# A change to a kernel

A Trainium2 kernel in raw Bass. Each change is traced through the code before it is run; then its result is given, and at the end why.

## The inputs

From the reference program:

~~~python
kernel_name = 'mk_seq_postln_d1_jaxref_r8_5413f3'
~~~

The reference program's inputs, by name, type and shape:

~~~text
L0_attn_x: float32 [4, 1024, 256]
L0_attn_Wq: float32 [256, 2048]
L0_attn_bq: float32 [2048]
L0_attn_Wk: float32 [256, 2048]
L0_attn_bk: float32 [2048]
L0_attn_Wv: float32 [256, 2048]
L0_attn_bv: float32 [2048]
L0_attn_Wo: float32 [2048, 256]
L0_attn_bo: float32 [256]
L0_ffn_w_gate: int8 [256, 1024]
L0_ffn_w_up: int8 [256, 1024]
L0_ffn_w_down: int8 [1024, 256]
L0_ffn_s_gate: float32 [1024]
L0_ffn_s_up: float32 [1024]
L0_ffn_s_down: float32 [256]
~~~

## The kernel

This version passes the check below. Parts that the changes do not touch are left out, as marked.

~~~python
import numpy as np
import concourse.bass as bass
from concourse import mybir
F32, F32R, BF16, I8 = mybir.dt.float32, mybir.dt.float32r, mybir.dt.bfloat16, mybir.dt.int8
ACT, ALU, AX = mybir.ActivationFunctionType, mybir.AluOpType, mybir.AxisListType
B, N, DIM = 4, 1024, 256
H, D = 16, 128
P = 128
KT = DIM // P
NT = N // P
GQ = 512
TPG = GQ // P
HEADS = B * H
PAIRS = HEADS // 2
INTER = 1024
JT = INTER // P
FG = B * N // GQ
SCALE = D ** -0.5
EPS = 1e-5
MASKED = -1e38
WQKV = 3 * KT * P
def layer(nc, x_rows, x_cols, w_heads, bias_qk, bias_v, wo_heads, bias_o, wg8, wu8, wd8, s_gate, s_up,
          s_down, rope_cos, rope_sin, ident_in, mask_in, out):
    def sb(name, shape, dt=F32):
        return nc.alloc_sbuf_tensor(name, shape, dt)
    def pb(name, cols):
        return nc.alloc_psum_tensor(name, [P, cols], F32)
    def sem(name):
        return nc.alloc_semaphore(name)
    recip_d = nc.dram_tensor("recip_d", (2, GQ), F32).ap()
    attn_d = nc.dram_tensor("attn_d", (B, P, NT, DIM), F32).ap()
    xT = sb("xT", [P, 2, KT, N], F32R)
    x_raw = sb("x_raw", [P, KT, N])
# ... lines 34 to 36 left out
    W = [sb(f"W{s}", [P, 2, 2, KT, P], F32R) for s in "AB"]
    WV = sb("WV", [P, 2, KT, 2, P], F32R)
    WO = sb("WO", [P, 2, 2, DIM], F32R)
    QK = [sb(f"QK{s}", [P, 2, 2, N], F32R) for s in "AB"]
    V = [sb(f"V{s}", [P, 2, NT, 2 * P], F32R) for s in "AB"]
    OT = [sb(f"OT{s}", [P, 2, N], F32R) for s in "AB"]
# ... lines 43 to 46 left out
    cos_t = sb("cos_t", [P, N])
    sin_t = sb("sin_t", [P, N])
    proj = sb("proj", [P, 2, GQ])
    swap = sb("swap", [P, 2, GQ])
    rot = sb("rot", [P, 4, GQ])
    norm_o = sb("norm_o", [P, 2, GQ])
# ... lines 53 to 59 stand in the diff
    bv_t = sb("bv_t", [P, H])
    neg_max = sb("neg_max", [P, NT])
# ... lines 62 to 65 left out
    sg_t = sb("sg_t", [P, 2, JT])
    bo_b = sb("bo_b", [P, DIM])
    sd_b = sb("sd_b", [P, DIM])
    stats = sb("stats", [P, 2, TPG, 6])
    mv = sb("mv", [P, 2, TPG, 2])
    var_eps = sb("var_eps", [P, 2, TPG])
    rstd = sb("rstd", [P, 2, TPG])
    minus_half = sb("minus_half", [P, TPG])
    S = [pb("S0", N), pb("S1", N)]
# ... lines 75 to 85 stand in the diff
    scored, transposed, attended, chunked, v_made, wo_made = (
        sem(n) for n in ("scored", "transposed", "attended", "chunked", "v_made", "wo_made"))
    exped, pt_hi, chunk_sb, rot_hi, v_hi, o_hi = (
        sem(n) for n in ("exped", "pt_hi", "chunk_sb", "rot_hi", "v_hi", "o_hi"))
    maxed, pt_lo, cos_done, rot_done, v_lo, o_norm, recip_ok, added = (
        sem(n) for n in ("maxed", "pt_lo", "cos_done", "rot_done", "v_lo", "o_norm", "recip_ok", "added"))
    bias_at, bias_o_at, o_biased = sem("bias_at"), sem("bias_o_at"), sem("o_biased")
    sin_done, rot_lo, o_lo = (sem(n) for n in ("sin_done", "rot_lo", "o_lo"))
# ... lines 94 to 96 left out
    def n_scored(n, s):
        return 8 * n + (s + 1)
# ... lines 99 to 106 left out
    def n_four(m, c):
        return 4 * m + (c + 1)
# ... lines 109 to 112 left out
    def n_v(n, par, i):
        return 2 * n_pair(n, par) + (i + 1)
    def n_v_all(head, par):
        return 2 * head + (4 if par == 0 else 2)
# ... lines 117 to 122 left out
    def n_x(b, half):
        return b * 2 + (half + 1)
# ... lines 125 to 132 left out
    def halves(a, part, half):
        return (a if part is None else a[:, part])[:, :, half * GQ:(half + 1) * GQ]
    def n_group(n, g):
        return 2 * n + (g + 1)
    def n_made(n, i):
        return 2 * (n - 2) + (i + 1)
    def n_added(n, i):
        return 2 * (n - 2) + (4 + i + 1)
    def wait(e, s, value):
        if not (isinstance(value, int) and value <= 0):
            e.wait_ge(s, value)
    def n_has(n, project):
        return project and not (isinstance(n, int) and n + 2 >= HEADS)
    def w_piece(n, s):
        return s - (4 if isinstance(n, int) and n < 0 else 2)
    def output_of(n, par, s, out_proj):
# ... lines 149 to 159 stand in the diff
        return g, j, max(0, j - TPG * g) * P
    def sequence_timelines(e, run):
        def four(first, next_x=None):
# ... lines 163 to 183 left out
    ffn_w = [xT[:, a, :, :].rearrange("p t n -> p (t n)") for a in range(2)] + [free_v[0]]
    x1T = [t.rearrange("p (a t q) -> p a t q", a=2, t=KT)
           for t in (free_v[1], OT[0][:, :, :].rearrange("p a n -> p (a n)"))]
    fuse = [q[:, :, :, :].rearrange("p a b n -> p (a b n)").rearrange("p (a j q) -> p a j q", a=2, q=GQ)
            for q in QK]
# ... lines 189 to 196 stand in the diff
    normalised = (x1_done, y_done)
    xt_up, xt_hi, xt_lo, gate_up, silued, fused, fuse_hi, fuse_lo, downed, down_read = (
# ... lines 199 to 204 stand in the diff
            held = resid[:, g * TPG + t:g * TPG + t + count, :]
        elif g < 5:
            held = late_rows[0][:, (g - 2) * TPG + t:(g - 2) * TPG + t + count, :]
        elif g == 5:
            held = late_rows[1][:, t:t + count, :]
        else:
            held = resid[:, (g - 4) * TPG + t:(g - 4) * TPG + t + count, :]
# ... lines 212 to 225 stand in the diff
                             (sd_b[:, :], s_down.to_broadcast([P, DIM]))):
                sp.dma_start(dst, src).then_inc(consts_in, 16)
            def run(n, par, vb, own, prev, project, out_proj, next_x=None):
# ... lines 229 to 260 left out
            sp.wait_ge(transposed, n_step(HEADS, 7))
            sp.dma_start(late_rows[0][:, 0:NT, :], attn_d[1]).then_inc(late_in, 16)
# ... lines 263 to 284 stand in the diff
                        nc.gpsimd.tensor_tensor(norm_o[:, g, :], norm_o[:, g, :],
                                                bias_o_m[:, q:q + 1].to_broadcast([P, GQ]),
                                                ALU.add).then_inc(o_biased, 1)
# ... lines 288 to 290 left out
                    if project and 1 <= s < 5:
                        c = s - 1
                        pool.wait_ge(swapped[c % 2], 32 * (2 * m + (c // 2 + 1)))
# ... lines 294 to 309 stand in the diff
                        q = QK[1 - par]
                        nc.gpsimd.tensor_tensor(q[:, c % 2, 1, half], rot[:, c, :],
# ... lines 312 to 314 left out
                        w_low(n + 2, par, w_piece(n, s))
                    if par == 0 and s == 1 and own and makes_v(n):
# ... lines 317 to 327 stand in the diff
            nc.gpsimd.memset(minus_half[:, :], -0.5).then_inc(half_in, 1)
            pool.wait_ge(half_in, 1)
            def inverse_root(w, g):
                pool.wait_ge(eps_in[w], g + 1)
# ... lines 332 to 350 stand in the diff
            act.dma_start(w_raw[:, :, :, :], qk_part(w_heads[0])).then_inc(W_in, 16)
            act.dma_start(wv_raw[:, :, :, :], v_part(w_heads[0:2])).then_inc(WV_in, 16)
# ... lines 353 to 364 left out
            def projection_bias(m, buf):
                nc.scalar.copy(bias_m[:, buf, :], bqk[:, :, head_column(m)].rearrange("p b h -> p (b h)")
                               ).then_inc(bias_at, 1)
# ... lines 368 to 376 left out
            def load_wv(n):
# ... lines 378 to 381 left out
                act.dma_start(wv_raw[:, :, :, :], v_part(src)).then_inc(WV_in, 16)
            w_high(0, 0, 0)
# ... lines 384 to 394 stand in the diff
                    if s < 4:
                        if own:
# ... lines 397 to 412 left out
                    if i is not None:
# ... lines 414 to 423 stand in the diff
                        act.wait_ge(o_norm, n_group(n - 1, g))
                        act.wait_ge(bias_o_at, n)
                        if not isinstance(n, int) or n > 2:
# ... lines 427 to 435 stand in the diff
                        act.wait_ge(rot_done, n_four(m, c))
                        copy(QK[nxt][:, c % 2, 0, half], rot[:, c, :]).then_inc(rot_hi, 1)
# ... lines 438 to 450 left out
                    if next_x is not None and par == 0 and s == 0:
                        act.wait_ge(added, n_added(n - (H - 2), 3))
                        act.dma_start(attn_d[bass.ds((next_x + 2) & 3, 1)].rearrange("b p t c -> (b p) t c"),
                                      half_resid(next_x)).then_inc(attn_out, 16)
                    if next_x is not None and par == 1 and s == 3:
# ... lines 456 to 465 stand in the diff
                        wait(act, WO_lo, (n - 1) >> 1)
                        pair = (n - 1) >> 1
                        src = wo_heads[pair % (H // 2)] if isinstance(n, int) else \
                            wo_heads[bass.ds(pair & (H // 2 - 1), 1), :, :].rearrange("b p n -> (b p) n")
                        act.dma_start(wo_raw[:, :, :], src.rearrange("p (h c) -> p h c", h=2)).then_inc(WO_in, 16)
                    if s == 7 and par == 1 and own:
# ... lines 472 to 477 stand in the diff
                wait(act, attended, n_step(n, k) - 2)
                copy(PT[:, k % 2, 0, c0:], TP[k % 2][:, c0:]).then_inc(pt_hi, 1)
# ... lines 480 to 486 left out
            def chunk_out(m, m_par, c):
# ... lines 488 to 490 left out
                nc.scalar.activation(proj[:, c % 2, :], S[c % 2][:, GQ:], ACT.Identity,
                                     bias=bias_m[:, m_par, c % 2:c % 2 + 1],
                                     scale=SCALE if c % 2 == 0 else 1.0).then_inc(chunk_sb, 1)
            def ffn_weights(piece):
                i, cols = piece // 2, slice((piece % 2) * INTER, (piece % 2 + 1) * INTER)
# ... lines 496 to 528 stand in the diff
                dve.wait_ge(x_hi, half + 1)
                sub(halves(xT, 1, half), halves(x_raw, None, half), halves(xT, 0, half).bitcast(F32)
                    ).then_inc(x_lo, 1)
                if half == 0:
                    dve.wait_ge(w_hi, 2)
# ... lines 534 to 552 stand in the diff
                        if s == 1:
# ... lines 554 to 563 stand in the diff
                    if prev and s in (0, 4):
# ... lines 565 to 574 left out
                    i = v_group(n, par, s)
# ... lines 576 to 585 stand in the diff
                        rotate_cos(s, m)
                    if s < 4 and prev:
# ... lines 588 to 597 stand in the diff
                wait(dve, exped, n_scored(n - 1, s))
                dve.nop(nofuse=True)
                nc.vector.tensor_tensor_reduce(row_view(prob[g][:, prob_at[g][i]:prob_at[g][i] + cols], s),
                                               score_view(S[s % 2], s), row_view(mask_row[:, N - cols:], s),
                                               -1.0, -MASKED, ALU.add, ALU.min,
                                               neg_max[:, s:s + 1]).then_inc(maxed, 1)
            def probs_lo(n, k):
                g, j, c0 = step(k)
# ... lines 606 to 612 stand in the diff
                    at = ((n - 2) // H % 2) * NT + 2 * i
                    into = resid[:, at:at + 2, :]
                else:
                    into = resid[:, bass.ds((((n - 2) >> 4) & 1) * NT + 2 * i, 2), :]
# ... lines 617 to 623 stand in the diff
                wait(dve, rot_lo, n_four(m - 1, c))
                nc.vector.tensor_tensor(rot[:, c, :], proj[:, c % 2, :], cos_t[:, half],
# ... lines 626 to 630 left out
            def ffn_down_weights():
                dve.wait_ge(w8_in, 48)
                dve.wait_ge(attended, n_step(HEADS - 1, 7))
                nc.vector.tensor_copy(ffn_w[2], w8[:, 2, :]).then_inc(w_ready, 1)
            def by_two(x):
                return x.unsqueeze(1).to_broadcast([P, 2, DIM])
            def moments(w, g):
                for t in range(TPG):
                    dve.wait_ge(summed[w], 2 * g + (t // 2 + 1))
                    wait(dve, averaged[w], TPG * g)
                    dve.nop(nofuse=True)
                    nc.vector.bn_stats(stats[:, w, t, :], rows(g, t)).then_inc(measured[w], 1)
                for t in range(TPG):
                    dve.wait_ge(measured[w], TPG * g + (t + 1))
                    wait(dve, normalised[w], TPG * g)
                    dve.nop(nofuse=True)
                    nc.vector.bn_aggr(mv[:, w, t, :], stats[:, w, t, :]).then_inc(averaged[w], 1)
                dve.wait_ge(averaged[w], TPG * g + TPG)
                wait(dve, powed[w], g)
                nc.vector.tensor_scalar(var_eps[:, w, :], mv[:, w, :, 1], EPS, None, ALU.add).then_inc(eps_in[w], 1)
            def normalise(w, g):
                dve.wait_ge(powed[w], g + 1)
                for t in range(TPG):
                    nc.vector.tensor_scalar(rows(g, t), rows(g, t), mv[:, w, t, 0:1], rstd[:, w, t:t + 1],
                                            ALU.subtract, ALU.mult).then_inc(normalised[w], 1)
            def first_sums(g):
                if g == 2:
                    dve.wait_ge(late_in, 48)
                if g == FG - 2:
                    dve.wait_ge(added, n_added(HEADS, 3))
                for pair in range(2):
                    two = rows(g, 2 * pair, 2)
                    nc.vector.tensor_tensor(two.rearrange("p (a c) -> p a c", a=2), two.rearrange(
                        "p (a c) -> p a c", a=2), by_two(bo_b[:, :]), ALU.add).then_inc(summed[0], 1)
            def down_scaled(g):
                for pair in range(2):
                    dve.wait_ge(downed, 8 * g + JT)
# ... lines 668 to 713 stand in the diff
            def run(n, par, vb, own, prev, project, out_proj, next_x=None):
                m, nxt = n + 1, 1 - par
# ... lines 716 to 753 left out
                def chunk(c):
# ... lines 755 to 763 left out
                    for i, (pw, px) in enumerate(((0, 0), (0, 1), (1, 0))):
                        for t in range(KT):
                            last = mm(S[c % 2][:, GQ:], W[nxt][:, c % 2, pw, t, :], xT[:, px, t, half],
# ... lines 767 to 773 stand in the diff
                    for t2 in range(2):
# ... lines 775 to 781 stand in the diff
                def output_read(s):
# ... lines 783 to 785 left out
                def output(s, nn, i):
                    if i == 0:
                        pe.wait_ge(WO_lo, nn >> 1)
                    pe.wait_ge(o_lo, n_group(nn - 1, i // 2))
                    if project:
                        pe.wait_ge(chunk_sb, n_four(m, s - 1))
                    pe.wait_ge(added, n_added(nn, i - 1))
                    for tile in range(2):
# ... lines 794 to 800 stand in the diff
                    if own:
# ... lines 802 to 812 left out
                    elif prev and s < 4:
                        attend(n, 2 * s - 2, nxt, before)
# ... lines 815 to 880 stand in the diff
    f = np.concatenate([f, f], axis=1).T.astype(np.float64)
# ... lines 882 to 923 left out
~~~

## The check

Each version is built for the chip and then run in the instruction-level simulator with its race detector on. The run must end, and the outputs must be finite and agree with the reference within bounds. A version can fail by a data race, a semaphore race, a deadlock, NaN or inf, wrong values, a read of memory that it has not written, or a refusal by the build. The simulator fills memory that was never written with NaN and refuses most reads of bytes that still belong to an earlier tile.

## Change 1, to the kernel above

~~~diff
--- before.py
+++ after.py
@@ -53,7 +53,6 @@
     recip_b = sb("recip_b", [P, 2, GQ])
     ident = sb("ident", [P, P])
     mask_row = sb("mask_row", [P, N], BF16)
-    zeros = sb("zeros", [P, GQ], BF16)
     bqk = sb("bqk", [P, 2, H])
     bias_m = sb("bias_m", [P, 2, 2])
     bias_o_m = sb("bias_o_m", [P, 2])
@@ -75,11 +74,14 @@
     TP = [pb("TP0", GQ), pb("TP1", GQ)]
     O = pb("O", GQ)
     PJ = pb("PJ", GQ)
-    v_psum = PJ[:, :].rearrange("p (t c) -> p t c", t=2)
+    def v_psum(n, i):
+        bank = (PJ, O, TP[0], TP[1])[i] if n < 0 else PJ
+        return bank[:, :].rearrange("p (t c) -> p t c", t=2)
     consts_in, resid_in, consts_ready = (sem(n) for n in ("consts_in", "resid_in", "consts_ready"))
     W_in, x_first, x_in = sem("W_in"), sem("x_first"), sem("x_in")
     WV_in, wv_hi, wv_lo = sem("WV_in"), sem("wv_hi"), sem("wv_lo")
     attn_out, attn_in, late_in = sem("attn_out"), sem("attn_in"), sem("late_in")
+    bias_in, half_downed = sem("bias_in"), sem("half_downed")
     WO_in = sem("WO_in")
     w_hi, w_lo, WO_hi, WO_lo = (sem(n) for n in ("w_hi", "w_lo", "WO_hi", "WO_lo"))
     x_hi, x_lo = sem("x_hi"), sem("x_lo")
@@ -149,11 +151,13 @@
         if not out_proj:
             return None
         if par == 0:
-            slots = {2: 0, 3: 1, 6: 2, 7: 3} if isinstance(n, int) and n == HEADS else {2: 0, 3: 1}
+            slots = {2: 0, 3: 1}
         else:
             slots = {1: 2, 2: 3}
         return (n - par, slots[s]) if s in slots else None
-    def output_bank(s):
+    def output_bank(n, s):
+        if n == HEADS:
+            return (PJ if s < 4 else TP[s % 2])[:, :]
         return S[(s + 1) % 2][:, GQ:]
     def step(k):
         g, j = (1, k) if k < 8 else (0, k - 8)
@@ -189,8 +193,7 @@
     fuse_f, silu = proj, swap
     down_s = norm_o[:, :, :].rearrange("p b (t c) -> p b t c", c=DIM)
     down_psum = [x[:, :].rearrange("p (t c) -> p t c", c=DIM) for x in (O, PJ)]
-    x1 = rot[:, :, 0:DIM]
-    w8_in, w_ready, half_in, x1_in = (sem(n) for n in ("w8_in", "w_ready", "half_in", "x1_in"))
+    w8_in, w_ready, half_in = (sem(n) for n in ("w8_in", "w_ready", "half_in"))
     summed, measured, averaged, eps_in, powed = (
         [sem(f"{n}{w}") for w in (1, 2)] for n in ("summed", "measured", "averaged", "eps_in", "powed"))
     x1_done, y_done, out_done = (sem(n) for n in ("x1_done", "y_done", "out_done"))
@@ -199,6 +202,12 @@
         sem(n) for n in ("xt_up", "xt_hi", "xt_lo", "gate_up", "silued", "fused", "fuse_hi", "fuse_lo", "downed",
                          "down_read"))
     DOWN_AFTER = {0: [-2], 1: [-1], 2: [], 3: [0, 1], 4: [2], 5: [3], 6: [4], 7: [5]}
+    BESIDE = 5
+    DOWN_AFTER_FIRST = {5: [0, 1], 6: [2, 3], 7: [4, 5]}
+    def turn_at(g):
+        return 6 if g == 0 else 4
+    def turned(g, t):
+        return PJ[:, :] if g == 0 else TP[t][:, :]
     late_rows = [p[:, 0:tiles * DIM].rearrange("p (t c) -> p t c", c=DIM) for p, tiles in ((prob[1], 12), (prob[0], 4))]
     def rows(g, t, count=1):
         if g < 2:
@@ -212,14 +221,16 @@
         return held.rearrange("p a c -> p (a c)")
     def groups(run):
         for g in range(FG):
-            run(g, g % 2, g == 0, g < FG - 1)
+            for j in range(BESIDE if g == 0 else 0, JT):
+                run(g, g % 2, g == 0, g < FG - 1, j)
     with nc.Block() as block:
         @block.sync
         def _(sp):
+            sp.dma_start(bqk[:, :, :], bias_qk).then_inc(bias_in, 16)
             for half, loaded in ((0, x_first), (1, x_in)):
                 sp.dma_start(halves(x_raw, None, half), x_cols[0][:, :, half * GQ:(half + 1) * GQ].rearrange(
                     "t p n -> p t n")).then_inc(loaded, 16)
-            for dst, src in ((bqk[:, :, :], bias_qk), (cos_t[:, :], rope_cos), (sin_t[:, :], rope_sin),
+            for dst, src in ((cos_t[:, :], rope_cos), (sin_t[:, :], rope_sin),
                              (ident[:, :], ident_in), (rot[:, 0, 0:P], mask_in), (bv_t[:, :], bias_v),
                              (sg_t[:, 0, :], s_gate), (sg_t[:, 1, :], s_up),
                              (bo_b[:, :], bias_o.to_broadcast([P, DIM])),
@@ -263,22 +274,24 @@
             sp.dma_start(late_rows[0][:, NT:NT + TPG, :], attn_d[2][:, 0:TPG, :]).then_inc(late_in, 16)
             sp.dma_start(late_rows[1], attn_d[2][:, TPG:NT, :]).then_inc(late_in, 16)
             out_v = out.rearrange("(g t p) c -> g p t c", t=TPG, p=P)
-            for g in range(FG):
-                sp.wait_ge(y_done, 4 * g + 4)
-                sp.dma_start(out_v[g], rows(g, 0, TPG).rearrange("p (t c) -> p t c", c=DIM)).then_inc(out_done, 16)
-            sp.wait_ge(out_done, 16 * FG)
+            pieces = [(g, 0, TPG) for g in range(FG - 1)] + [(FG - 1, 0, 2), (FG - 1, 2, 2)]
+            for g, t, tiles in pieces:
+                sp.wait_ge(y_done, TPG * g + t + tiles)
+                sp.dma_start(out_v[g][:, t:t + tiles, :], rows(g, t, tiles).rearrange("p (t c) -> p t c", c=DIM)
+                             ).then_inc(out_done, 16)
+            sp.wait_ge(out_done, 16 * (FG + 1))
         @block.gpsimd
         def _(pool):
             def run(n, par, vb, own, prev, project, out_proj, next_x=None):
                 m = n + 1
                 for s in range(8):
-                    if isinstance(n, int) and n == HEADS - 1 and s == 2:
+                    if n == HEADS - 2 and s == 2:
                         inverse_root(0, 0)
                     if prev and par == 0 and s == 0:
                         pool.wait_ge(WO_hi, n >> 1)
                         nc.gpsimd.tensor_tensor(WO[:, :, 1, :], wo_raw[:, :, :], WO[:, :, 0, :].bitcast(F32),
                                                 ALU.subtract).then_inc(WO_lo, 1)
-                    if prev and s in (1, 7):
+                    if prev and s in (1, 5 if n == HEADS else 7):
                         g = s // 4
                         q, o = (1 - par) , slice(g * GQ, (g + 1) * GQ)
                         pool.wait_ge(o_hi, n_group(n - 1, g))
@@ -294,16 +307,12 @@
                         half = slice((c // 2) * GQ, (c // 2 + 1) * GQ)
                         nc.gpsimd.tensor_tensor(swap[:, c % 2, :], swap[:, c % 2, :], sin_t[:, half],
                                                 ALU.mult).then_inc(sin_done, 1)
-                        pool.wait_ge(sin_done, n_four(m, c))
-                        pool.wait_ge(cos_done, n_four(m, c))
-                        nc.gpsimd.tensor_tensor(rot[:, c, :], rot[:, c, :], swap[:, c % 2, :],
-                                                ALU.add).then_inc(rot_done, 1)
-                    if next_x is not None and par == 0 and s in (2, 5):
-                        half = s // 4
-                        pool.wait_ge(x_hi, n_x(next_x, half))
-                        nc.gpsimd.tensor_tensor(halves(xT, 1, half), halves(x_raw, None, half),
-                                                halves(xT, 0, half).bitcast(F32), ALU.subtract).then_inc(x_lo, 1)
-                    if project and 3 <= s < 7:
+                        if n >= 0:
+                            pool.wait_ge(sin_done, n_four(m, c))
+                            pool.wait_ge(cos_done, n_four(m, c))
+                            nc.gpsimd.tensor_tensor(rot[:, c, :], rot[:, c, :], swap[:, c % 2, :],
+                                                    ALU.add).then_inc(rot_done, 1)
+                    if project and 3 <= s < 7 and n >= 0:
                         c = s - 3
                         pool.wait_ge(rot_hi, n_four(m, c))
                         half = slice((c // 2) * GQ, (c // 2 + 1) * GQ)
@@ -317,11 +326,13 @@
                         pool.wait_ge(wv_hi, (n >> 1) + 2)
                         nc.gpsimd.tensor_tensor(by_head(1), wv_raw[:, :, :, :], by_head(0).bitcast(F32),
                                                 ALU.subtract).then_inc(wv_lo, 1)
+                    if n == HEADS and s < BESIDE:
+                        group(0, 0, True, True, s)
             def w_low(m, buf, q):
                 pool.wait_ge(w_hi, n_w(m, q))
                 nc.gpsimd.tensor_tensor(W[buf][:, q, 1, :, :], w_raw[:, q, :, :],
                                         W[buf][:, q, 0, :, :].bitcast(F32), ALU.subtract).then_inc(w_lo, 1)
-            pool.wait_ge(consts_in, 16 * 10)
+            pool.wait_ge(consts_in, 16 * 9)
             pool.wait_ge(w_lo, 2)
             pool.wait_ge(wv_lo, 1)
             pool.wait_ge(x_lo, 2)
@@ -332,19 +343,23 @@
                 wait(pool, normalised[w], TPG * g)
                 nc.gpsimd.tensor_tensor(rstd[:, w, :], var_eps[:, w, :], minus_half[:, :], ALU.pow
                                         ).then_inc(powed[w], 1)
+            def group(g, par, first, more, j):
+                pool.wait_ge(fuse_hi, 8 * g + (j + 1))
+                nc.gpsimd.tensor_tensor(fuse[j % 2][:, 1, j // 2, :], fuse_f[:, j % 2, :],
+                                        fuse[j % 2][:, 0, j // 2, :].bitcast(F32),
+                                        ALU.subtract).then_inc(fuse_lo, 1)
+                if more and j == 1:
+                    inverse_root(0, g + 1)
+                if not first and j == 4:
+                    inverse_root(1, g - 1)
             sequence_timelines(pool, run)
-            def group(g, par, first, more):
-                for j in range(JT):
-                    pool.wait_ge(fuse_hi, 8 * g + (j + 1))
-                    nc.gpsimd.tensor_tensor(fuse[j % 2][:, 1, j // 2, :], fuse_f[:, j % 2, :],
-                                            fuse[j % 2][:, 0, j // 2, :].bitcast(F32),
-                                            ALU.subtract).then_inc(fuse_lo, 1)
-                    if more and j == 1:
-                        inverse_root(0, g + 1)
-                    if not first and j == 4:
-                        inverse_root(1, g - 1)
             groups(group)
-            inverse_root(1, FG - 1)
+            pool.wait_ge(y_done, TPG * (FG - 1))
+            for half in range(2):
+                two = slice(2 * half, 2 * half + 2)
+                pool.wait_ge(eps_in[1], FG + half)
+                nc.gpsimd.tensor_tensor(rstd[:, 1, two], var_eps[:, 1, two], minus_half[:, two], ALU.pow
+                                        ).then_inc(powed[1], 1)
         @block.scalar
         def _(act):
             copy = lambda o, i: nc.scalar.activation(o, i, ACT.Copy)
@@ -384,11 +399,11 @@
             x_high(0, 0)
             w_high(0, 0, 1)
             wv_high(0)
+            act.wait_ge(consts_ready, 1)
+            projection_bias(0, 0)
             x_high(0, 1)
             load_w(1)
             load_wv(-2)
-            act.wait_ge(consts_ready, 1)
-            projection_bias(0, 0)
             def run(n, par, vb, own, prev, project, out_proj, next_x=None):
                 m, nxt = n + 1, 1 - par
                 for s in range(8):
@@ -414,10 +429,7 @@
                         act.wait_ge(v_made, n_v(n, par, i))
                         if par == 0:
                             wait(act, attended, n_step(n, 7))
-                        copy(V[1 - vb][:, 0, 2 * i:2 * i + 2, :], v_psum).then_inc(v_hi, 1)
-                    if isinstance(n, int) and n == HEADS and s == 4:
-                        for t in range(TPG):
-                            fixed_x1(0, t)
+                        copy(V[1 - vb][:, 0, 2 * i:2 * i + 2, :], v_psum(n, i)).then_inc(v_hi, 1)
                     if prev and s in (0, 4):
                         g = s // 4
                         o = slice(g * GQ, (g + 1) * GQ)
@@ -427,9 +439,8 @@
                             act.wait_ge(added, n_added(n, -1) if par == 0 else n_added(n - 1, 2 * g + 1))
                         nc.scalar.activation(OT[nxt][:, 0, o], norm_o[:, g, :], ACT.Identity,
                                              bias=bias_o_m[:, nxt:nxt + 1]).then_inc(o_hi, 1)
-                    if isinstance(n, int) and n == HEADS and s == 5:
-                        for t in range(KT):
-                            x1T_high(0, 0, t)
+                    if n == HEADS - 2 and s in (5, 7):
+                        x1T_high(0, 0, s // 7)
                     if project and 3 <= s < 7:
                         c = s - 3
                         half = slice((c // 2) * GQ, (c // 2 + 1) * GQ)
@@ -456,10 +467,10 @@
                         act.wait_ge(attn_out, next_x * 16)
                         act.dma_start(half_resid(next_x), x_rows[bass.ds(next_x, 1)].rearrange("b p t c -> (b p) t c")
                                       ).then_inc(resid_in, 16)
-                    if isinstance(n, int) and n == HEADS - 2 and s == 0:
+                    if n == HEADS - 8 and s == 0:
                         act.wait_ge(added, n_added(HEADS - H, 3))
                         act.dma_start(attn_d[B - 2], resid[:, 0:NT, :]).then_inc(attn_out, 16)
-                    if isinstance(n, int) and n == HEADS - 2 and s == 6:
+                    if n == HEADS - 6 and s == 6:
                         act.wait_ge(attn_out, 16 * B)
                         act.dma_start(resid[:, 0:NT, :], attn_d[0]).then_inc(attn_in, 16)
                     if s == 3 and par == 1 and own:
@@ -472,6 +483,8 @@
                         wait(act, wo_made, 2 * (n - 1))
                         act.wait_ge(WO_in, 8 * (n + 1))
                         copy(WO[:, :, 0, :], wo_raw[:, :, :]).then_inc(WO_hi, 1)
+                    if n == HEADS and s < BESIDE:
+                        group(0, 0, True, True, s)
             def probs_hi(n, k):
                 g, j, c0 = step(k)
                 act.wait_ge(transposed, n_step(n, k))
@@ -496,33 +509,27 @@
                 act.wait_ge(w8_in, 48)
                 act.wait_ge(chunked, n_four(HEADS - 1, 3))
                 copy(ffn_w[i][:, cols], w8[:, i, cols]).then_inc(w_ready, 1)
-            def fixed_x1(g, t):
-                act.wait_ge(x1_done, TPG * g + (t + 1))
-                wait(act, xt_up, 2 * g)
-                copy(x1[:, t, :], rows(g, t)).then_inc(x1_in, 1)
             def x1T_high(g, par, t):
                 act.wait_ge(xt_up, KT * g + (t + 1))
-                copy(x1T[par][:, 0, t, :], TP[t][:, :]).then_inc(xt_hi, 1)
+                copy(x1T[par][:, 0, t, :], turned(g, t)).then_inc(xt_hi, 1)
+            def group(g, par, first, more, j):
+                act.wait_ge(gate_up, 16 * g + (2 * j + 1))
+                wait(act, fused, 8 * g + (j - 1))
+                nc.scalar.activation(silu[:, j % 2, :], S[j % 2][:, 0:GQ], ACT.Silu,
+                                     scale=sg_t[:, 0, j:j + 1]).then_inc(silued, 1)
+                act.wait_ge(fused, 8 * g + (j + 1))
+                wait(act, downed, 8 * (g - 1) + (j + 1))
+                copy(fuse[j % 2][:, 0, j // 2, :], fuse_f[:, j % 2, :]).then_inc(fuse_hi, 1)
+                if more and j == turn_at(g) + 1:
+                    for t in range(KT):
+                        x1T_high(g + 1, 1 - par, t)
             sequence_timelines(act, run)
-            def group(g, par, first, more):
-                for j in range(JT):
-                    act.wait_ge(gate_up, 16 * g + (2 * j + 1))
-                    wait(act, fused, 8 * g + (j - 1))
-                    nc.scalar.activation(silu[:, j % 2, :], S[j % 2][:, 0:GQ], ACT.Silu,
-                                         scale=sg_t[:, 0, j:j + 1]).then_inc(silued, 1)
-                    act.wait_ge(fused, 8 * g + (j + 1))
-                    wait(act, downed, 8 * (g - 1) + (j + 1))
-                    copy(fuse[j % 2][:, 0, j // 2, :], fuse_f[:, j % 2, :]).then_inc(fuse_hi, 1)
-                    if more and j == 4:
-                        for t in range(TPG):
-                            fixed_x1(g + 1, t)
-                    if more and j == 6:
-                        for t in range(KT):
-                            x1T_high(g + 1, 1 - par, t)
             groups(group)
         @block.vector
         def _(dve):
             sub = lambda o, a, b: nc.vector.tensor_tensor(o, a, b, ALU.subtract)
+            dve.wait_ge(bias_in, 16)
+            nc.vector.tensor_scalar(bqk[:, 0, :], bqk[:, 0, :], SCALE, None, ALU.mult).then_inc(consts_ready, 1)
             dve.wait_ge(w_hi, 1)
             sub(W[0][:, 0, 1, :, :], w_raw[:, 0, :, :], W[0][:, 0, 0, :, :].bitcast(F32)).then_inc(w_lo, 1)
             for half in range(2):
@@ -534,19 +541,17 @@
                     sub(W[0][:, 1, 1, :, :], w_raw[:, 1, :, :], W[0][:, 1, 0, :, :].bitcast(F32)).then_inc(w_lo, 1)
                     dve.wait_ge(wv_hi, 1)
                     sub(by_head(1), wv_raw[:, :, :, :], by_head(0).bitcast(F32)).then_inc(wv_lo, 1)
-            dve.wait_ge(consts_in, 16 * 10)
-            nc.vector.tensor_scalar(bqk[:, 0, :], bqk[:, 0, :], SCALE, None, ALU.mult).then_inc(consts_ready, 1)
+            dve.wait_ge(consts_in, 16 * 9)
             nc.vector.memset(mask_row[:, 0:N - P], 0.0).then_inc(consts_ready, 1)
             nc.vector.tensor_copy(mask_row[:, N - P:], rot[:, 0, 0:P]).then_inc(consts_ready, 1)
-            nc.vector.memset(zeros[:, :], 0.0).then_inc(consts_ready, 1)
-            dve.wait_ge(consts_ready, 4)
+            dve.wait_ge(consts_ready, 3)
             def run(n, par, vb, own, prev, project, out_proj, next_x=None):
                 m, nxt = n + 1, 1 - par
                 for s in range(8):
                     if isinstance(n, int) and n == 1 and s == 7:
                         dve.wait_ge(resid_in, 16 * 2)
                         nc.vector.memset(stats[:, 0, 0, :], 0.0).then_inc(added, 4)
-                    if isinstance(n, int) and n == HEADS - 1:
+                    if n == HEADS - 2:
                         if s == 0:
                             dve.wait_ge(attn_in, 16)
                             first_sums(0)
@@ -554,10 +559,8 @@
                             moments(0, 0)
                         if s == 3:
                             normalise(0, 0)
-                        if s == 5:
-                            ffn_down_weights()
-                    if isinstance(n, int) and n == HEADS and s == 5:
-                        x1T_low(0, 0)
+                    if n == HEADS - 1 and s == 5:
+                        ffn_down_weights()
                     if own:
                         dve.wait_ge(scored, n_scored(n, s))
                         masked_scores(n, s)
@@ -576,10 +579,10 @@
                     if i is not None:
                         dve.wait_ge(v_hi, n_v(n, par, i))
                         tiles = slice(2 * i, 2 * i + 2)
-                        sub(V[1 - vb][:, 1, tiles, :], v_psum, V[1 - vb][:, 0, tiles, :].bitcast(F32)).then_inc(v_lo, 1)
+                        sub(V[1 - vb][:, 1, tiles, :], v_psum(n, i), V[1 - vb][:, 0, tiles, :].bitcast(F32)).then_inc(v_lo, 1)
                     done = output_of(n, par, s, out_proj)
                     if done:
-                        add_output(s, *done)
+                        add_output(n, s, *done)
                     if s < 4 and prev:
                         probs_lo(n, 2 * s)
                     if s < 3 and project:
@@ -588,10 +591,31 @@
                         probs_lo(n, 2 * s + 1)
                     if s == 3 and project:
                         rotate_cos(s, m)
+                    if n < 0 and 1 <= s < 5:
+                        c = s - 1
+                        dve.wait_ge(sin_done, n_four(m, c))
+                        dve.wait_ge(cos_done, n_four(m, c))
+                        nc.vector.tensor_tensor(rot[:, c, :], rot[:, c, :], swap[:, c % 2, :],
+                                                ALU.add).then_inc(rot_done, 1)
+                    if n < 0 and 3 <= s < 7:
+                        c = s - 3
+                        half = slice((c // 2) * GQ, (c // 2 + 1) * GQ)
+                        dve.wait_ge(rot_hi, n_four(m, c))
+                        sub(QK[nxt][:, c % 2, 1, half], rot[:, c, :], QK[nxt][:, c % 2, 0, half].bitcast(F32)
+                            ).then_inc(rot_lo, 1)
+                    if next_x is not None and par == 0 and s in (2, 5):
+                        half = s // 4
+                        dve.wait_ge(x_hi, n_x(next_x, half))
+                        sub(halves(xT, 1, half), halves(x_raw, None, half), halves(xT, 0, half).bitcast(F32)
+                            ).then_inc(x_lo, 1)
                     if own and s == 4:
                         reciprocal(n, 0)
                     if prev and s == 0:
                         reciprocal(n - 1, 1)
+                    if n == HEADS - 2 and s in (5, 7):
+                        x1T_low(0, 0, s // 7)
+                    if n == HEADS and s < BESIDE:
+                        group(0, 0, True, True, s)
             def masked_scores(n, s):
                 g, i, cols = s // TPG, s % TPG, (s + 1) * P
                 wait(dve, transposed, n_step(n, 7) if g else n_step(n - 1, 11))
@@ -606,7 +630,7 @@
                 dve.wait_ge(pt_hi, n_step(n, k))
                 sub(PT[:, k % 2, 1, c0:], TP[k % 2][:, c0:],
                     PT[:, k % 2, 0, c0:].bitcast(F32)).then_inc(pt_lo, 1)
-            def add_output(s, n, i):
+            def add_output(at_n, s, n, i):
                 dve.wait_ge(wo_made, n_made(n, i))
                 dve.wait_ge(added, n_added(n, -1))
                 if isinstance(n, int):
@@ -617,7 +641,7 @@
                 if i == 0:
                     dve.wait_ge(resid_in, (((n - 2) >> 4) + 2) * 16)
                 into = into.rearrange("p a c -> p (a c)")
-                nc.vector.tensor_tensor(into, into, output_bank(s), ALU.add).then_inc(added, 1)
+                nc.vector.tensor_tensor(into, into, output_bank(at_n, s), ALU.add).then_inc(added, 1)
             def rotate_cos(c, m):
                 half = slice((c // 2) * GQ, (c // 2 + 1) * GQ)
                 dve.wait_ge(chunk_sb, n_four(m, c))
@@ -668,46 +692,72 @@
                     dve.wait_ge(summed[1], 2 * g)
                     nc.vector.tensor_tensor(down_s[:, pair, :, :], down_psum[pair], by_two(sd_b[:, :]),
                                             ALU.mult).then_inc(down_read, 1)
+            def second_sum(g, pair):
+                two = rows(g, 2 * pair, 2)
+                dve.wait_ge(down_read, 2 * g + (pair + 1))
+                dve.wait_ge(x1_done, TPG * g + TPG)
+                nc.vector.tensor_tensor(two, two, down_s[:, pair, :, :].rearrange("p t c -> p (t c)"),
+                                        ALU.add).then_inc(summed[1], 1)
             def second_sums(g):
                 for pair in range(2):
-                    two = rows(g, 2 * pair, 2)
-                    dve.wait_ge(down_read, 2 * g + (pair + 1))
-                    dve.wait_ge(x1_done, TPG * g + TPG)
-                    nc.vector.tensor_tensor(two, two, down_s[:, pair, :, :].rearrange("p t c -> p (t c)"),
-                                            ALU.add).then_inc(summed[1], 1)
-            def x1T_low(g, par):
-                for t in range(KT):
-                    dve.wait_ge(xt_hi, KT * g + (t + 1))
-                    sub(x1T[par][:, 1, t, :], TP[t][:, :], x1T[par][:, 0, t, :].bitcast(F32)).then_inc(xt_lo, 1)
+                    second_sum(g, pair)
+            def x1T_low(g, par, t):
+                dve.wait_ge(xt_hi, KT * g + (t + 1))
+                sub(x1T[par][:, 1, t, :], turned(g, t), x1T[par][:, 0, t, :].bitcast(F32)).then_inc(xt_lo, 1)
+            def group(g, par, first, more, j):
+                if j == 2 and not first:
+                    down_scaled(g - 1)
+                dve.wait_ge(gate_up, 16 * g + (2 * j + 2))
+                dve.wait_ge(silued, 8 * g + (j + 1))
+                wait(dve, fuse_lo, 8 * g + (j - 1))
+                nc.vector.scalar_tensor_tensor(fuse_f[:, j % 2, :], S[j % 2][:, GQ:], sg_t[:, 1, j:j + 1],
+                                               silu[:, j % 2, :], ALU.mult, ALU.mult).then_inc(fused, 1)
+                if more and j == 0:
+                    first_sums(g + 1)
+                if more and j == 1:
+                    moments(0, g + 1)
+                if not first and j == 2:
+                    second_sums(g - 1)
+                if more and j == 3:
+                    normalise(0, g + 1)
+                if not first and j == 4:
+                    moments(1, g - 1)
+                if not first and j == 6:
+                    normalise(1, g - 1)
+                if more and j == turn_at(g) + 1:
+                    for t in range(KT):
+                        x1T_low(g + 1, 1 - par, t)
+                if first and j == BESIDE:
+                    for i in (2, 3):
+                        add_output(HEADS, 4 + i, HEADS, i)
+            def last_half(half):
+                g, two = FG - 1, slice(2 * half, 2 * half + 2)
+                dve.wait_ge(half_downed, half + 1)
+                dve.wait_ge(summed[1], 2 * g + half)
+                nc.vector.tensor_tensor(down_s[:, half, :, :], down_psum[half], by_two(sd_b[:, :]),
+                                        ALU.mult).then_inc(down_read, 1)
+                second_sum(g, half)
+                for t in (2 * half, 2 * half + 1):
+                    dve.wait_ge(summed[1], 2 * g + half + 1)
+                    dve.wait_ge(averaged[1], TPG * g)
+                    dve.nop(nofuse=True)
+                    nc.vector.bn_stats(stats[:, 1, t, :], rows(g, t)).then_inc(measured[1], 1)
+                for t in (2 * half, 2 * half + 1):
+                    dve.wait_ge(measured[1], TPG * g + (t + 1))
+                    dve.wait_ge(y_done, TPG * g)
+                    dve.nop(nofuse=True)
+                    nc.vector.bn_aggr(mv[:, 1, t, :], stats[:, 1, t, :]).then_inc(averaged[1], 1)
+                dve.wait_ge(averaged[1], TPG * g + 2 * half + 2)
+                dve.wait_ge(powed[1], g)
+                nc.vector.tensor_scalar(var_eps[:, 1, two], mv[:, 1, two, 1], EPS, None, ALU.add).then_inc(eps_in[1], 1)
             sequence_timelines(dve, run)
-            def group(g, par, first, more):
-                for j in range(JT):
-                    if j == 2 and not first:
-                        down_scaled(g - 1)
-                    dve.wait_ge(gate_up, 16 * g + (2 * j + 2))
-                    dve.wait_ge(silued, 8 * g + (j + 1))
-                    wait(dve, fuse_lo, 8 * g + (j - 1))
-                    nc.vector.scalar_tensor_tensor(fuse_f[:, j % 2, :], S[j % 2][:, GQ:], sg_t[:, 1, j:j + 1],
-                                                   silu[:, j % 2, :], ALU.mult, ALU.mult).then_inc(fused, 1)
-                    if more and j == 0:
-                        first_sums(g + 1)
-                    if more and j == 1:
-                        moments(0, g + 1)
-                    if not first and j == 2:
-                        second_sums(g - 1)
-                    if more and j == 3:
-                        normalise(0, g + 1)
-                    if not first and j == 4:
-                        moments(1, g - 1)
-                    if not first and j == 6:
-                        normalise(1, g - 1)
-                    if more and j == 6:
-                        x1T_low(g + 1, 1 - par)
             groups(group)
-            down_scaled(FG - 1)
-            second_sums(FG - 1)
-            moments(1, FG - 1)
-            normalise(1, FG - 1)
+            for half in range(2):
+                last_half(half)
+            for t in range(TPG):
+                dve.wait_ge(powed[1], FG + t // 2)
+                nc.vector.tensor_scalar(rows(FG - 1, t), rows(FG - 1, t), mv[:, 1, t, 0:1], rstd[:, 1, t:t + 1],
+                                        ALU.subtract, ALU.mult).then_inc(y_done, 1)
         @block.tensor
         def _(pe):
             mm = nc.tensor.matmul
@@ -767,7 +817,8 @@
                                       start=i == 0 and t == 0, stop=i == 2 and t == KT - 1)
                     last.then_inc(chunked, 1)
                 def values(i):
-                    wait(pe, v_lo, n_v(n, par, i) - 1)
+                    if n >= 0:
+                        pe.wait_ge(v_lo, n_v(n, par, i) - 1)
                     if i % 2 == 0:
                         pe.wait_ge(wv_lo, (n_pair(n, par) >> 1) + 1)
                         pe.wait_ge(x_lo, n_x(n_pair(n, par) >> 4, i // 2))
@@ -775,7 +826,7 @@
                         tok = slice((2 * i + t2) * P, (2 * i + t2 + 1) * P)
                         for z, (px, pw) in enumerate(((0, 0), (0, 1), (1, 0))):
                             for t in range(KT):
-                                last = mm(v_psum[:, t2, :], xT[:, px, t, tok],
+                                last = mm(v_psum(n, i)[:, t2, :], xT[:, px, t, tok],
                                           WV[:, pw, t, :, :].rearrange("p h c -> p (h c)"),
                                           start=z == 0 and t == 0, stop=z == 2 and t == KT - 1)
                     last.then_inc(v_made, 1)
@@ -794,7 +845,7 @@
                         tok = slice((2 * i + tile) * P, (2 * i + tile + 1) * P)
                         order = [(h, a, b) for h in range(2) for a, b in ((0, 0), (0, 1), (1, 0))]
                         for z, (h, po, pw) in enumerate(order):
-                            last = mm(output_bank(s)[:, tile * DIM:(tile + 1) * DIM], OT[h][:, po, tok],
+                            last = mm(output_bank(n, s)[:, tile * DIM:(tile + 1) * DIM], OT[h][:, po, tok],
                                       WO[:, h, pw, :], start=z == 0, stop=z == len(order) - 1)
                     last.then_inc(wo_made, 1)
                 for s in range(8):
@@ -815,66 +866,79 @@
                         transposes(2 * s)
                         attend(n, 2 * s - 1, nxt, before)
                         transposes(2 * s + 1)
-                    if isinstance(n, int) and n == HEADS and s == 5:
-                        x1_transposes(0)
                     i = v_group(n, par, s)
                     if s == 4 and i is not None:
                         values(i)
                     if s == 4 and prev:
                         attend(n, 6, nxt, before)
                         attend(n, 7, nxt, before)
+                    if n == 0 and s == 4:
+                        pe.wait_ge(v_lo, n_v_all(0, 0))
                     if s >= 4 and own:
                         transposes(s + 4)
                     if s > 4 and i is not None:
                         values(i)
+                    if n == HEADS - 2 and s in (5, 7):
+                        if s == 5:
+                            pe.wait_ge(v_lo, n_v_all(HEADS - 1, 1))
+                        x1_transposes(0, s // 7)
                     if s > 4 and own:
                         attend(n, s + 3, par, vb)
-            def x1_transposes(g):
-                pe.wait_ge(x1_in, g * TPG + TPG)
-                wait(pe, xt_lo, 2 * g)
-                for t in range(KT):
-                    for i in range(TPG):
-                        last = nc.tensor.transpose(TP[t][:, i * P:(i + 1) * P], x1[:, i, t * P:(t + 1) * P],
-                                                   ident[:, :])
-                    last.then_inc(xt_up, 1)
-            sequence_timelines(pe, run)
-            pe.wait_ge(added, n_added(HEADS, 3))
-            pe.wait_ge(w_ready, 5)
-            def down(g, j):
+                    if n == HEADS and s == 0:
+                        pe.wait_ge(maxed, n_scored(HEADS - 1, 7))
+                        pe.wait_ge(added, n_added(HEADS - 2, 3))
+                        pe.wait_ge(w_ready, 5)
+                    if n == HEADS and s < BESIDE:
+                        group(0, 0, True, True, s)
+                if n == HEADS:
+                    group(0, 0, True, True, BESIDE)
+                    output(6, n, 2)
+                    output(7, n, 3)
+            def x1_transposes(g, t):
+                pe.wait_ge(x1_done, g * TPG + TPG)
+                wait(pe, xt_lo, 2 * g - 1 + t if g else t)
+                for i in range(TPG):
+                    last = nc.tensor.transpose(turned(g, t)[:, i * P:(i + 1) * P], rows(g, i)[:, t * P:(t + 1) * P],
+                                               ident[:, :])
+                last.then_inc(xt_up, 1)
+            def down(g, j, tiles=range(TPG)):
                 pe.wait_ge(fuse_lo, 8 * g + (j + 1))
-                if j == 0:
-                    wait(pe, down_read, 2 * g)
-                    for bank in (O, PJ):
-                        mm(bank[:, :], zeros[:, 0:P], zeros[:, :], start=True, stop=False)
-                for i in range(TPG):
+                if j == 0 and g == 0:
+                    pe.wait_ge(o_norm, n_group(HEADS - 1, 1))
+                    pe.wait_ge(added, n_added(HEADS, 3))
+                elif j == 0:
+                    pe.wait_ge(down_read, 2 * g)
+                for i in tiles:
                     for part in range(2):
                         last = mm(down_psum[i // 2][:, i % 2, :], fuse[j % 2][:, part, j // 2, i * P:(i + 1) * P],
                                   ffn_w[2].rearrange("p (j c) -> p j c", j=JT)[:, j, :],
-                                  start=False, stop=j == JT - 1 and part == 1 and i % 2 == 1)
-                last.then_inc(downed, 1)
-            def group(g, par, first, more):
-                pe.wait_ge(xt_lo, KT * g + KT)
-                for j in range(JT):
-                    wait(pe, silued, 8 * g + (j - 1))
-                    wait(pe, fused, 8 * g + (j - 1))
-                    for u in range(2):
-                        for t in range(KT):
-                            for part in range(2):
-                                last = mm(S[j % 2][:, u * GQ:(u + 1) * GQ],
-                                          ffn_w[u].rearrange("p (t c) -> p t c", t=KT)[:, t, j * P:(j + 1) * P],
-                                          x1T[par][:, part, t, :], start=t == 0 and part == 0,
-                                          stop=t == KT - 1 and part == 1)
-                        last.then_inc(gate_up, 1)
-                    for dj in DOWN_AFTER[j]:
-                        if dj >= 0:
-                            down(g, dj)
-                        elif not first:
-                            down(g - 1, dj + JT)
-                    if more and j == 5:
-                        x1_transposes(g + 1)
+                                  start=j == 0 and part == 0 and i % 2 == 0,
+                                  stop=j == JT - 1 and part == 1 and i % 2 == 1)
+                return last
+            def group(g, par, first, more, j):
+                if j == 0:
+                    pe.wait_ge(xt_lo, KT * g + KT)
+                wait(pe, silued, 8 * g + (j - 1))
+                wait(pe, fused, 8 * g + (j - 1))
+                for u in range(2):
+                    for t in range(KT):
+                        for part in range(2):
+                            last = mm(S[j % 2][:, u * GQ:(u + 1) * GQ],
+                                      ffn_w[u].rearrange("p (t c) -> p t c", t=KT)[:, t, j * P:(j + 1) * P],
+                                      x1T[par][:, part, t, :], start=t == 0 and part == 0,
+                                      stop=t == KT - 1 and part == 1)
+                    last.then_inc(gate_up, 1)
+                for dj in DOWN_AFTER_FIRST.get(j, []) if first else DOWN_AFTER[j]:
+                    down(*((g, dj) if dj >= 0 else (g - 1, dj + JT))).then_inc(downed, 1)
+                if more and j == turn_at(g):
+                    for t in range(KT):
+                        x1_transposes(g + 1, t)
+            sequence_timelines(pe, run)
             groups(group)
-            for j in (JT - 2, JT - 1):
-                down(FG - 1, j)
+            for half in range(2):
+                for j in (JT - 2, JT - 1):
+                    last = down(FG - 1, j, (2 * half, 2 * half + 1))
+                last.then_inc(half_downed, 1)
 def rope_tables():
     inv = (1.0 / 10000.0 ** (np.arange(0, D, 2, dtype=np.float32) / np.float32(D))).astype(np.float32)
     f = (np.arange(N, dtype=np.float32)[:, None] * inv[None, :]).astype(np.float32)
~~~

### Trace

1. Diff, in order.
   - `zeros` is removed. `v_psum` becomes a function over PJ, O, TP0, TP1 when `n < 0`.
   - New semaphores are `bias_in` and `half_downed`. `output_of` and `output_bank(n, s)` change: at n = HEADS, PJ for s < 4, else TP[s % 2].
   - `x1` and `x1_in` go. `BESIDE = 5`, `DOWN_AFTER_FIRST`, `turn_at` and `turned` arrive. `groups` now loops over j.
   - SP: `bqk` load moves to `bias_in`; the final output is split in two pieces.
   - Pool: the prologue's rotation add and low part, and every x low part, move to DVE. `group(0, ..., s)` runs inside run HEADS. The last inverse root is halved.
   - ACT: the bias copy is earlier, attn store/reload move to n = 56 and 58, x1T work moves to n = 62, group is per j.
   - DVE: matching moves, plus `last_half`.
   - PE: v banks, output banks, x1 transposes at n = 62, groups beside run HEADS, `down` with its own start flag, a halved tail.

2. Constants. Does removing one DMA and one increment break a count? The SP list falls from ten to nine entries, and Pool and DVE wait `16 * 9`. `consts_ready` gets 3 increments, and DVE waits 3. ACT's wait for 1 needs only the `bqk` scale, which waits `bias_in` 16. This closes on the printed lines.

3. Values in the prologue. Groups i = 0..3 go once each to PJ, O, TP0, TP1, so no reuse wait is needed among them. Head 0 first touches TP at `transposes(s + 4)`, s = 4, after `pe.wait_ge(v_lo, n_v_all(0, 0))`, that is 4. O is written later, behind the same wait. PE values at n = 0 wait `v_lo`. Closed.

4. Prologue rotation on DVE. `rot_done` counts 1..4 come from DVE and 5 onward from Pool. Could Pool's fifth come early? Pool waits `cos_done` 5, which DVE posts in run 0, after DVE has waited `rot_hi` up to 4, and ACT posts the fourth only after `rot_done` 4. The order holds. For `rot_lo`, Pool's first needs `cos_done` 5, later on the same DVE queue than the four subtracts, and the Trainium skill's PSUM page describes the VectorE queue as strict FIFO.

5. `down` without the zero matmul. In bank O, tile i = 0, part 0 starts and clears the bank's bits; part 1 adds. Tile i = 1, part 0 lands on columns 256..511 with clear bits and overwrites; part 1 adds. PJ is the same for i = 2, 3. The Trainium skill's PSUM page gives exactly this idiom: `first_mm` only on the first matmul issued in the bank, other groups on disjoint columns. Closed.

6. Attention rows. At n = 56 the store of `attn_d[B - 2]` waits `n_added(48, 3)` = 92 + 8 = 100. It is the fourth store, after the three with `next_x` = 1, 2, 3, so `attn_out` reaches 64 = `16 * B` and the reload at n = 58 can go. Whether n is a Python int there is decided in left-out lines of `sequence_timelines`; no verdict is drawn from it.

7. x1 at n = 62. DVE sums, measures and normalises at s = 0, 1, 3; Pool's power is at s = 2. PE transposes into PJ at s = 5 after `v_lo` 128 and `x1_done` 4. Tile t = 1 waits `xt_lo` 1, which DVE posts at the end of s = 5. At run 64, `xt_lo` 2 precedes group 0, so `output` into PJ at s = 2 finds it read. No cycle here.

8. Run HEADS on PE, first trips. At s = 0 PE waits `maxed` for head 63, `n_added(62, 3)` = 128 and `w_ready` 5, then runs `group(0, 0, True, True, s)` for j = 0..4. `DOWN_AFTER_FIRST.get(j, [])` is empty for those j. The S banks are free by the `maxed` and `added` waits. Outputs i = 0 and 1 go out at s = 2 and 3, since `output_of` now has only `{2: 0, 3: 1}`.

9. After the loop over s, PE has
   `group(0, 0, True, True, BESIDE)`, then `output(6, n, 2)`, then `output(7, n, 3)`.
   What does j = 5 do? It issues the gate and up matmuls, then iterates `DOWN_AFTER_FIRST[5] = [0, 1]`, hence `down(0, 0)`. That function, for j = 0 and g = 0, waits `pe.wait_ge(added, n_added(HEADS, 3))`.

10. Value of that wait: 2 * (64 - 2) + (4 + 3 + 1) = 132. Increments of `added`: the memset gives 4. Pairs n = 2, 4, ..., 64 are 32 pairs with four adds each, 128. The total is exactly 132, so the wait needs every add, i = 2 and i = 3 of pair 64 included.

11. Who gives the last two? Only DVE, in `if first and j == BESIDE: for i in (2, 3): add_output(HEADS, 4 + i, HEADS, i)`. `add_output` waits `wo_made` for `n_made(64, 2)` = 124 + 3 = 127. PE has by then posted 4 for each of the 31 earlier pairs, 124, and 2 for pair 64, so 126. Number 127 is posted by `output(6, n, 2)`, which stands after `down(0, 0)` on the same PE queue. `added` stays at 130. PE waits for DVE and DVE for PE.

12. Could another path release it? The `added` increments are in the memset and `add_output` only. `output_of` at n = 64 no longer has slots 6 and 7. ACT and Pool do not touch the semaphore. The cycle does not depend on timing.

13. A second count disagrees nearby: `groups` starts g = 0 at j = BESIDE = 5, so PE would run j = 5 again and post two extra `gate_up` and two extra `downed`, while ACT, DVE and Pool run it once. That lies behind the stall and is not reached.

14. The tail, briefly. `eps_in[1]` reaches 8 and 9 for the two halves, Pool posts `powed[1]` to 8 and 9, and DVE waits `FG + t // 2`. SP waits `16 * (FG + 1)` for nine pieces. These agree but come later.

15. Weighing. The early moves close. The wait for 132 in `down(0, 0)` is ahead of the outputs it depends on, on one in-order queue, on every schedule. The forecast is that PE and DVE stop against each other in run HEADS.

Verdict before the run: it deadlocks (chance of passing: 7 in 100).

### Result

The version deadlocked.

~~~text
DeadlockException: Deadlock detected!
simulate(): machine quiescent with 41 timeline(s) still parked — deadlock:
  core 0 I-11388: parked on SemWait { wait: SyncWait { sync_type: semaphore, id: 171, ant_name: Some("gate_up"), wait_mode: sem_ge_imm, wait_value: Some(13), wait_reg: None }, receive_overhead_ns: 4 }
  core 0 I-1361: parked on SemWait { wait: SyncWait { sync_type: semaphore, id: 166, ant_name: Some("y_done"), wait_mode: sem_ge_imm, wait_value: Some(4), wait_reg: None }, receive_overhead_ns: 0 }
  core 0 I-18321: parked on SemWait { wait: SyncWait { sync_type: semaphore, id: 126, ant_name: Some("wo_made"), wait_mode: sem_ge_imm, wait_value: Some(127), wait_reg: None }, receive_overhead_ns: 11 }
  core 0 I-36165: parked on SemWait { wait: SyncWait { sync_type: semaphore, id: 140, ant_name: Some("added"), wait_mode: sem_ge_imm, wait_value: Some(132), wait_reg: None }, receive_overhead_ns: 29 }
~~~

## Trying a fix

Steps 10 and 11 found it: PE's `down(0, 0)` awaits `added` 132, DVE `wo_made` 127. With the wait for 132 kept in `down(0, 0)`, a repair must put both outputs between j = 5's gate/up and the first down, since `output(7, n, 3)` awaits `added` 131, and end step 13's second j = 5.

~~~diff
--- before.py
+++ after.py
@@ -204,5 +204,5 @@
     DOWN_AFTER = {0: [-2], 1: [-1], 2: [], 3: [0, 1], 4: [2], 5: [3], 6: [4], 7: [5]}
     BESIDE = 5
-    DOWN_AFTER_FIRST = {5: [0, 1], 6: [2, 3], 7: [4, 5]}
+    DOWN_AFTER_FIRST = {6: [0, 1, 2], 7: [3, 4, 5]}
     def turn_at(g):
         return 6 if g == 0 else 4
@@ -220,7 +220,7 @@
             held = resid[:, (g - 4) * TPG + t:(g - 4) * TPG + t + count, :]
         return held.rearrange("p a c -> p (a c)")
-    def groups(run):
+    def groups(run, start=BESIDE):
         for g in range(FG):
-            for j in range(BESIDE if g == 0 else 0, JT):
+            for j in range(start if g == 0 else 0, JT):
                 run(g, g % 2, g == 0, g < FG - 1, j)
     with nc.Block() as block:
@@ -935,5 +935,5 @@
                         x1_transposes(g + 1, t)
             sequence_timelines(pe, run)
-            groups(group)
+            groups(group, BESIDE + 1)
             for half in range(2):
                 for j in (JT - 2, JT - 1):
~~~

PE posts `gate_up` 12 and goes straight to the outputs; DVE can finish j = 5 and raise `added` to 132 before j = 6 asks for it. Six downs remain for group 0, two follow in group 1, so `downed` reaches 8. The transposes into TP still follow the wait for 132. The remaining risk is a race or a wrong count in the later groups and the halved tail, which the stall hid; their printed counts agree. Chance of passing: 83 in 100.

The patched version passed the check.

In the simulator the patched version ran to its end, with no race reported and with values within the bounds; it was not run on a chip. The three hunks ran only together. The demand that both outputs stand after j = 5's gate and up matmuls was too strict: only `output(7, n, 3)` waits for `added` 131, which DVE posts after `gate_up` 12. By the printed waits, `output(6, n, 2)` needs `added` 130 and could also stand before those matmuls. The patch cures the fault and adds no wait. It gives up the two downs at j = 5: downs 0 to 2 now follow j = 6's gate and up matmuls, and downs 3 to 5 follow j = 7's.

## Why change 1 failed

The rule comes from the code: a wait may not stand ahead, on one in-order queue, of the work that it needs. Before the change, the slots `{2: 0, 3: 1, 6: 2, 7: 3}` put all four outputs of pair 64 inside the run, before `pe.wait_ge(added, n_added(HEADS, 3))`. A chip would likely hang too (not run): the Trainium skill's hang page names unsatisfiable semaphore waits as a cause.

The trace in hindsight. The forecast was right, by the real cause; steps 9 to 11 decided it. Step 12 is false as worded where it says that ACT and Pool do not touch `added`: ACT waits on it, for example in `act.wait_ge(added, n_added(HEADS - H, 3))`. Neither engine increments it in the printed lines, so the conclusion stands. Step 13's second fault, the repeated j = 5, was real in the code but hidden by the stall; the patched version starts the PE's `groups` at `BESIDE + 1`. Step 6 left the type of `n` to left-out lines, and the pass settles that the moves to 56 and 58 work in the simulator. Steps 3, 4, 5, 7 and 14 describe code that the patched version keeps.

To carry over. When work is moved past a wait on the same queue, follow the count that the wait asks for back through the other engines, here from `added` through DVE to `wo_made`, and check that what it needs from this queue is issued before the wait. When a loop is split, check that its second part does not issue the boundary index again.
